# A change to a kernel

A Trainium2 kernel in raw Bass. Each change is traced through the code before it is run; then its result is given, and at the end why.

## The inputs

From the reference program:

~~~python
kernel_name = 'mk_decoder_postln_d1_seqx_r4_22a964'
~~~

The reference program's inputs, by name, type and shape:

~~~text
x: float32 [32, 256, 256]
ctx_1024: float32 [32, 120, 256]
L0_attn_latent_w: float32 [256, 72]
L0_attn_latent_b: float32 [72]
L0_attn_Wd_w: float32 [16, 256, 72]
L0_attn_Wd_b: float32 [16, 72]
L0_attn_out_w: float32 [1152, 256]
L0_attn_out_b: float32 [256]
L0_xattn_Wq: float32 [256, 16, 64]
L0_xattn_Wk: float32 [256, 16, 64]
L0_xattn_Wv: float32 [256, 16, 64]
L0_xattn_Wo: float32 [16, 64, 256]
L0_ffn_gate_w: float32 [16, 256]
L0_ffn_Wg: float32 [16, 512, 256]
L0_ffn_Wu: float32 [16, 512, 256]
L0_ffn_Wd: float32 [16, 256, 512]
L0_ffn_Ws_g: float32 [512, 256]
L0_ffn_Ws_u: float32 [512, 256]
L0_ffn_Ws_d: float32 [256, 512]
~~~

## The kernel

This version passes the check below. Parts that the changes do not touch are left out, as marked.

~~~python
from contextlib import ExitStack
import numpy as np
import concourse.bass as bass
from concourse import mybir
F32 = mybir.dt.float32
F32R = mybir.dt.float32r
U32 = mybir.dt.uint32
ALU = mybir.AluOpType
ACT = mybir.ActivationFunctionType
AXIS = mybir.AxisListType
P = 128
B, T, C = 32, 256, 256
H, L = 16, 72
S, DH = 120, 64
E, F = 16, 512
CAP = int(T * 2.0 / E)
KC = C // P
TT = T // P
NP = H // 2
# ... lines 20 to 22 left out
FT = F // P
KS = E * CAP // P
# ... lines 25 to 34 left out
CROSS_SCALE = float(DH) ** -0.5
# ... lines 36 to 42 left out
def upto(J, g, per=1, more=0):
    return J * (BODY * per) + (per * (g + 1) + more)
def upto_seq(J, b, per=1, more=0):
# ... lines 46 to 53 left out
    for J in range(first):
# ... lines 55 to 57 left out
    for J in range(end, after):
# ... lines 59 to 67 left out
class Alloc:
    def __init__(self, nc, ctx, tag):
        self.nc, self.ctx, self.tag, self.sems = nc, ctx, tag, []
        ctx.callback(self.clear)
    def sb(self, name, shape, dt=F32):
        return self.ctx.enter_context(self.nc.sbuf_tensor(f"{self.tag}_{name}", shape, dt))
    def split(self, name, shape):
        return self.sb(name + "_hi", shape, F32R), self.sb(name + "_lo", shape, F32R)
    def sem(self, name):
        self.sems.append(self.nc.alloc_semaphore(name=f"{self.tag}_{name}"))
        return self.sems[-1]
    def clear(self):
        self.nc.clear_and_free_semaphores(self.sems)
# ... lines 81 to 87 stand in the diff
        lw_hi, lw_lo = al.split("lw", [P, KC, P])
        ow = al.sb("ow", [P, 2, H * C], F32R)
        qbias, lbias, obias = al.sb("qbias", [P, H]), al.sb("lbias", [P, 1]), al.sb("obias", [P, C])
# ... lines 91 to 94 left out
        x_hi, x_lo = al.split("xT", [P, 2, KC, T])
# ... lines 96 to 98 left out
        kv_hi, kv_lo = al.split("kv", [P, 2, TT, P])
        q_hi, q_lo = al.split("q", [P, RING, 2, T])
# ... lines 101 to 115 left out
        w_in, w_hi, w_lo, const = al.sem("w_in"), al.sem("w_hi"), al.sem("w_lo"), al.sem("const")
# ... lines 117 to 138 left out
        block = ctx.enter_context(nc.Block())
        @block.sync
        def _(sp):
            sp.dma_start(wd_raw[:], d["wd"].rearrange("(k p) n -> p k n", p=P)).then_inc(w_in, 16)
            sp.dma_start(lw_raw[:], d["lw"].rearrange("(k p) n -> p k n", p=P)).then_inc(w_in, 16)
            sp.dma_start(qbias[:], d["qbias"]).then_inc(w_in, 16)
            sp.dma_start(lbias[:], d["lbias"]).then_inc(w_in, 16)
            def body(J):
                for i in range(2):
# ... lines 148 to 151 left out
                        sp.dma_start(x_res[:, i], d["x"][J * 2 + i].rearrange("(t p) c -> p t c", p=P)).then_inc(res_in[i], 16)
                    if isinstance(J, int) and J == 0 and i == 1:
# ... lines 154 to 159 stand in the diff
                        sp.dma_start(d["x1"][J * 2 + (i - 3)].rearrange("(t p) c -> p t c", p=P), x1[:, k]).then_inc(x1_out[k], 16)
            over_bodies(sp, body, 2, BODIES, BODIES + 2)
# ... lines 162 to 164 left out
        def _(pool):
            pool.memset(mask[:], 0.0).then_inc(const, 1)
            pool.memset(half[:], -0.5).then_inc(const, 1)
            pool.memset(minus_low[:], -1.0).then_inc(const, 1)
            pool.memset(f32(kvT_b[:]), 0.0).then_inc(const, 1)
            pool.wait_ge(const, 4)
            pool.affine_select(out=minus_low[:], in_=minus_low[:], compare_op=ALU.is_ge, fill=0.0, base=-L,
                               pattern=[[0, 1]], channel_multiplier=1).then_inc(const, 1)
            pool.affine_select(out=mask[:, 0], in_=mask[:, 0], compare_op=ALU.is_ge, fill=MASKED, base=0,
                               pattern=[[-1, P]], channel_multiplier=1).then_inc(const, 1)
            pool.affine_select(out=mask[:, 2], in_=mask[:, 2], compare_op=ALU.is_ge, fill=MASKED, base=0,
                               pattern=[[-1, P]], channel_multiplier=1).then_inc(const, 1)
            pool.wait_ge(const, 7)
# ... lines 178 to 215 left out
        def _(pe):
# ... lines 217 to 297 left out
        def _(act):
            act.wait_ge(w_in, 64)
            act.activation(wd_hi[:], wd_raw[:], ACT.Copy).then_inc(w_hi, 1)
            act.activation(lw_hi[:], lw_raw[:], ACT.Copy).then_inc(w_hi, 1)
            def body(J):
                for m in range(BODY):
                    if m % NP == 0 and seq_exists(J, m // NP):
# ... lines 305 to 307 left out
                        act.activation(x_hi[:, b], xT_raw[:, b], ACT.Copy).then_inc(xhi_done, 1)
# ... lines 309 to 327 left out
                    if step_exists(J, g):
# ... lines 329 to 331 left out
                        act.activation(y_hi[:, r].rearrange("l h t -> l (h t)"), PV[:], ACT.Copy).then_inc(yhi_done, 1)
                    g = m - TL
                    if step_exists(J, g):
                        r = g % RING
                        for hh in range(2):
# ... lines 337 to 339 left out
                            act.activation(pT_hi[:, r, hh], TR[hh][:, 0:3 * P], ACT.Copy).then_inc(pThi_done, 1)
                    if m % NP == KV_TR and seq_exists(J, (m - KV_TR) // NP):
# ... lines 342 to 344 left out
                        act.activation(kv_hi[:, b % 2].rearrange("p t l -> p (t l)"), KV[:, T:T + TT * P],
                                       ACT.Copy).then_inc(kvhi_done, 1)
                    g = m - SL
                    if step_exists(J, g):
                        r = g % RING
                        for hh in range(2):
                            for t in range(TT):
# ... lines 352 to 354 left out
                                act.activation(prob[:, r, hh, cols], prob[:, r, hh, cols], ACT.Exp, bias=shift[:, r, n:n + 1],
                                               scale=-1.0, accum_out=total[:, r, n:n + 1]).then_inc(exp_done, 1)
                    if isinstance(J, int) and J == 0 and m < OW_PARTS:
# ... lines 358 to 360 left out
                        act.activation(ow_flat[:, part], ow_raw_flat[:, part], ACT.Copy).then_inc(owhi_done, 1)
            over_bodies(act, body, 1, BODIES, BODIES + 1)
        @block.vector
        def _(dve):
            for n, (lo, hi, raw) in enumerate(((wd_lo, wd_hi, wd_raw), (lw_lo, lw_hi, lw_raw))):
                dve.wait_ge(w_hi, n + 1)
                dve.tensor_tensor(lo[:], raw[:], f32(hi[:]), ALU.subtract).then_inc(w_lo, 1)
            dve.wait_ge(const, 7)
            def body(J):
                for m in range(BODY):
                    if m % NP == 0 and seq_exists(J, m // NP):
                        b = m // NP
                        need(dve, xhi_done, upto_seq(J, b))
                        dve.tensor_tensor(x_lo[:, b], xT_raw[:, b], f32(x_hi[:, b]), ALU.subtract).then_inc(xlo_done, 1)
                    if m % NP == KV_MM and seq_exists(J, (m - KV_MM) // NP):
                        b = (m - KV_MM) // NP
                        need(dve, kvT_done, upto_seq(J, b, 3))
                        dve.tensor_tensor(kvT_b[AT:AT + REST, b % 2], kvT[0:REST, :], f32(kvT_b[0:REST, b % 2]),
                                          ALU.subtract).then_inc(kvTb_done, 1)
# ... lines 380 to 406 left out
                    if step_exists(J, g):
                        r, p = g % RING, g % NP
                        need(dve, qhi_done, upto(J, g, 2))
                        for hh in range(2):
                            h = 2 * p + hh
                            dve.scalar_tensor_tensor(out=q_lo[0:AT, r, hh], in0=Q[0:AT, hh * T:hh * T + T], scalar=qbias[0:AT, h:h + 1],
                                                     in1=f32(q_hi[0:AT, r, hh]), op0=ALU.add, op1=ALU.subtract).then_inc(qlo_done, 1)
                    g = m - PL
                    if step_exists(J, g):
                        r = g % RING
                        need(dve, yhi_done, upto(J, g))
                        dve.tensor_tensor(y_lo[0:AT, r].rearrange("l h t -> l (h t)"), PV[0:AT, :],
                                          f32(y_hi[0:AT, r].rearrange("l h t -> l (h t)")), ALU.subtract).then_inc(ylo_done, 1)
                    g = m - TL
                    if step_exists(J, g):
                        r = g % RING
                        for hh in range(2):
                            need(dve, pThi_done, upto(J, g, 2, hh - 1))
                            dve.tensor_tensor(pT_lo[:, r, hh], TR[hh][:, 0:3 * P], f32(pT_hi[:, r, hh]),
                                              ALU.subtract).then_inc(pTlo_done, 1)
                    if m % NP == KV_TR and seq_exists(J, (m - KV_TR) // NP):
                        b = (m - KV_TR) // NP
                        need(dve, kvhi_done, upto_seq(J, b))
                        dve.tensor_tensor(kv_lo[:, b % 2].rearrange("p t l -> p (t l)"), KV[:, T:T + TT * P],
                                          f32(kv_hi[:, b % 2].rearrange("p t l -> p (t l)")), ALU.subtract).then_inc(kv_done, 1)
                    if m % NP == (NORM + 1) % NP and seq_exists(J, (m - NORM - 1) // NP):
# ... lines 433 to 435 left out
                        for t in range(TT):
                            ins = dve.tensor_scalar(x1[:, b % 2, t], res[:, t], meanvar[:, t, 0:1], rstd[:, t:t + 1],
                                                    ALU.subtract, ALU.mult)
# ... lines 439 to 449 left out
                    if isinstance(J, int) and J == 0 and m < OW_PARTS:
                        part = slice(m * OW_COLS, (m + 1) * OW_COLS)
                        need(dve, owhi_done, m + 1)
# ... lines 453 to 459 stand in the diff
        shapes = {"wq": [P, KC, H * DH], "wk": [P, KC, H * DH], "wv": [P, KC, H * DH], "wo": [P, NP, C]}
        w = {n: al.split(n, shapes[n]) for n in names}
        gate_hi, gate_lo = al.split("gate", [P, KC, E])
        gate_raw = al.sb("gate_raw", [P, KC, E])
# ... lines 464 to 466 left out
        xT_hi, xT_lo = al.split("xT", [P, 2, KC, T])
        cT_raw = al.sb("cT_raw", [P, KC, 2, S])
        cT_hi, cT_lo = al.split("cT", [P, KC, 2, S])
        q_hi, q_lo = al.split("q", [P, RING, T])
# ... lines 471 to 474 left out
        pT_hi, pT_lo = al.split("pT", [S, RING, 2, T])
        c_hi, c_lo = al.split("c", [P, RING, T])
        res = al.sb("res", [P, TT, C])
        stats, meanvar = al.sb("stats", [P, TT, 6]), al.sb("meanvar", [P, TT, 2])
        var_eps, rstd = al.sb("var_eps", [P, TT]), al.sb("rstd", [P, TT])
# ... lines 480 to 491 stand in the diff
        c_in, res_in = al.sem("c_in"), al.sem("res_in")
# ... lines 493 to 510 left out
        block = ctx.enter_context(nc.Block())
        @block.sync
        def _(sp):
            def body(J):
# ... lines 515 to 517 left out
                        sp.dma_start(cT_raw[:, :, i], d["ctxT"][J * 2 + i].rearrange("(k p) s -> p k s", p=P)).then_inc(c_in, 16)
                for i in range(2):
# ... lines 520 to 525 stand in the diff
                    if seq_exists(J, i - 3):
# ... lines 527 to 537 stand in the diff
        @block.gpsimd
        def _(pool):
            pool.memset(half[:], -0.5).then_inc(const, 1)
            zeros = [k_hi[0:DH, :, :, S:2 * S], k_lo[0:DH, :, :, S:2 * S], k_hi[DH:P, :, :, 0:S], k_lo[DH:P, :, :, 0:S],
                     v_hi[:, :, :, DH:2 * DH], v_lo[:, :, :, DH:2 * DH]]
            pool.wait_ge(w_lo, len(names))
            for n, t in enumerate(zeros):
                pool.wait_ge(const, n + 1)
                pool.memset(f32(t), 0.0).then_inc(const, 1)
            pool.wait_ge(const, 7)
# ... lines 548 to 564 left out
        def _(pe):
            first_use = {1: (w_lo, 1), QL: (w_lo, 3), SL: (const, 7), OL: (w_lo, 5)}
            def body(J):
                for m in range(BODY):
# ... lines 569 to 652 left out
                    if m % NP == GATE % NP and seq_exists(J, (m - GATE) // NP):
# ... lines 654 to 656 left out
                        for t in range(TT):
                            tk = slice(t * P, t * P + P)
                            for k in range(KC):
                                mm = three(pe, M[:, t * E:t * E + E], x2T_hi[:, k, tk], x2T_lo[:, k, tk], gate_hi[:, k],
                                           gate_lo[:, k], k == 0, k == KC - 1)
                        mm.then_inc(g_mm, 1)
                    g = m - OL
                    if step_exists(J, g):
# ... lines 665 to 668 left out
                        for t in range(TT):
                            tk = slice(t * P, t * P + P)
                            mm = three(pe, O[:, t * C:t * C + C], c_hi[:, r, tk], c_lo[:, r, tk], w["wo"][0][:, p], w["wo"][1][:, p],
                                       p == 0 and t == 0, p == NP - 1)
                        mm.then_inc(o_mm, 1)
# ... lines 674 to 684 stand in the diff
                        need(act, c_in, J * 32 + 32)
                        need(act, v_mm, J * 4)
                        need(act, k_mm, J * NP)
                        act.activation(cT_hi[:], cT_raw[:], ACT.Copy).then_inc(chi_done, 1)
                    if m % NP == 0 and seq_exists(J, m // NP):
                        b = m // NP
# ... lines 691 to 696 stand in the diff
                        if n == 0:
                            need(act, cx_mm, upto(J, (b - 1) * NP - 1))
                        for hh in range(2):
                            ins = act.activation(v_hi[:, b, n * NP // 2:(n + 1) * NP // 2, hh * 2 * DH:hh * 2 * DH + DH],
                                                 M[0:S, :].rearrange("s (p h k) -> s p h k", h=2, k=DH)[:, :, hh], ACT.Copy)
                        ins.then_inc(vhi_done, 1)
                    g = m - QL
                    if step_exists(J, g):
# ... lines 705 to 707 left out
                        act.activation(q_hi[:, r], Q, ACT.Copy).then_inc(qhi_done, 1)
# ... lines 709 to 718 left out
                    if step_exists(J, g):
# ... lines 720 to 722 left out
                        act.activation(c_hi[:, r], CX[:, 0:T], ACT.Copy).then_inc(cxhi_done, 1)
                    g = m - TL
                    if step_exists(J, g):
# ... lines 726 to 728 left out
                        act.activation(pT_hi[:, r].rearrange("s h t -> s (h t)"), TR[0:S, :], ACT.Copy).then_inc(pThi_done, 1)
                    if m % NP == X2T % NP and seq_exists(J, (m - X2T) // NP):
# ... lines 731 to 733 left out
                        act.activation(x2T_hi[:].rearrange("p k t -> p (k t)"), XT[:], ACT.Copy).then_inc(x2Thi_done, 1)
                    if m % NP == GATE % NP and seq_exists(J, (m - GATE) // NP):
                        b = (m - GATE) // NP
                        need_alone(act, g_mm, upto_seq(J, b), spare_act)
                        act.activation(logits[:, J * 2 + b].rearrange("p t e -> p (t e)"), M[:, 0:TT * E], ACT.Copy).then_inc(g_done, 1)
# ... lines 739 to 746 left out
                                act.activation(prob[:, r, t, hh], SC[g % 2][:, n * S:n * S + S], ACT.Exp, bias=shift[:, r, n:n + 1],
                                               accum_out=total[:, r, n:n + 1]).then_inc(exp_done, 1)
# ... lines 749 to 761 stand in the diff
                        need(dve, chi_done, J + 1)
                        dve.tensor_tensor(cT_lo[:], cT_raw[:], f32(cT_hi[:]), ALU.subtract).then_inc(clo_done, 1)
                    if m % NP == 0 and seq_exists(J, m // NP):
                        b = m // NP
# ... lines 766 to 771 stand in the diff
                        for hh in range(2):
                            at = (slice(None), b, slice(n * NP // 2, (n + 1) * NP // 2), slice(hh * 2 * DH, hh * 2 * DH + DH))
                            ins = dve.tensor_tensor(v_lo[at], M[0:S, :].rearrange("s (p h k) -> s p h k", h=2, k=DH)[:, :, hh],
                                                    f32(v_hi[at]), ALU.subtract)
# ... lines 776 to 794 left out
                    if step_exists(J, g):
# ... lines 796 to 799 left out
                        dve.tensor_tensor(q_lo[:, r], Q, f32(q_hi[:, r]), ALU.subtract).then_inc(qlo_done, 1)
# ... lines 801 to 808 left out
                    if step_exists(J, g):
                        r = g % RING
                        need(dve, cxhi_done, upto(J, g))
                        dve.tensor_tensor(c_lo[:, r], CX[:, 0:T], f32(c_hi[:, r]), ALU.subtract).then_inc(cxlo_done, 1)
                    g = m - TL
                    if step_exists(J, g):
                        r = g % RING
                        need(dve, pThi_done, upto(J, g))
                        dve.tensor_tensor(pT_lo[:, r].rearrange("s h t -> s (h t)"), TR[0:S, :],
                                          f32(pT_hi[:, r].rearrange("s h t -> s (h t)")), ALU.subtract).then_inc(pTlo_done, 1)
# ... lines 819 to 836 left out
                    if m % NP == X2T % NP and seq_exists(J, (m - X2T) // NP):
                        b = (m - X2T) // NP
                        need(dve, x2Thi_done, upto_seq(J, b))
                        dve.tensor_tensor(x2T_lo[:].rearrange("p k t -> p (k t)"), XT[:],
                                          f32(x2T_hi[:].rearrange("p k t -> p (k t)")), ALU.subtract).then_inc(x2Tlo_done, 1)
            over_bodies(dve, body, 1, BODIES, BODIES + 1)
def route(nc, bank, ident, logits, index_col, weight_col, token_of, ahead, d):
    with ExitStack() as ctx:
        al = Alloc(nc, ctx, "rt")
# ... lines 846 to 853 left out
        soft, exp_done = al.sem("soft"), al.sem("exp_done")
# ... lines 855 to 861 stand in the diff
        @block.sync
# ... lines 863 to 868 stand in the diff
                pool.iota(first_token[:, q], pattern=[[T * GB, NG], [T * Q4, GB // Q4]], base=T * q, channel_multiplier=0,
                          allow_small_or_imprecise_dtypes=True).then_inc(const, 1)
            for e in range(2):
                pool.wait_ge(ahead.whi_done, e + 1)
                for part in range(N_W // 512):
# ... lines 874 to 879 stand in the diff
            act.activation(ex[:], ex[:], ACT.Exp).then_inc(exp_done, 1)
# ... lines 881 to 886 stand in the diff
                               bank[3][0:CAP].rearrange("c (b k q) -> c q b k", k=KS, q=Q4)[:, q], ACT.Copy).then_inc(weights_done, 1)
        @block.tensor
        def _(pe):
            pe.wait_ge(soft, 5)
            for g in range(NG):
                for t in range(TT):
                    at = (g % 2) * T + t * P
                    mm = pe.transpose(bank[g // 2][:, at:at + P], score[:, t, g * P:g * P + P], ident[:])
# ... lines 895 to 897 left out
            for g in range(NG):
                mm = pe.transpose(bank[3][0:CAP, g * P:g * P + P], value[:, g], ident[:])
# ... lines 900 to 905 left out
        def _(dve):
# ... lines 907 to 909 left out
            dve.tensor_tensor(ex[:], rows_of, bc(best[:]), ALU.subtract).then_inc(soft, 1)
# ... lines 911 to 920 left out
            for n in range(NG // 2):
                dve.wait_ge(s_tr, n + 1)
                dve.tensor_copy(left[:, 2 * n:2 * n + 2].rearrange("p g t -> p (g t)"), bank[n][:]).then_inc(left_done, 1)
# ... lines 924 to 938 left out
            dve.wait_ge(const, Q4)
            for q in range(Q4):
                dve.tensor_tensor(token_of[q * CAP:(q + 1) * CAP].rearrange("c e (g h) -> c g h e", g=NG),
                                  bank[2][0:CAP].rearrange("c (g h q e) -> c q g h e", g=NG, q=Q4, e=E)[:, q],
                                  first_token[:, q].rearrange("c g (h o) -> c g h o", o=1).broadcast_to([CAP, NG, GB // Q4, E]),
                                  ALU.add).then_inc(col_done, 1)
            for q in range(Q4):
                dve.tensor_copy(index_col[q * CAP:(q + 1) * CAP].rearrange("c b k o -> c b (k o)"),
                                bank[2][0:CAP].rearrange("c (b k q) -> c q b k", k=KS, q=Q4)[:, q]).then_inc(col_done, 1)
# ... lines 948 to 952 left out
WG, WU, WD = slice(0, KC * F), slice(KC * F, 2 * KC * F), slice(2 * KC * F, 2 * KC * F + FT * C)
class ExpertWeights:
    def __init__(self, al):
        self.w_raw = al.sb("w_raw", [P, 2, N_W])
# ... lines 957 to 962 stand in the diff
                     d[name][e].rearrange("(k p) n -> p k n", p=P)).then_inc(ahead.w_in[i], 16)
def experts(nc, bank, ident, token_of, ahead, d):
    with ExitStack() as ctx:
        al = Alloc(nc, ctx, "ex")
        w_raw, w_hi, w_lo, w_in, whi_done, wlo_done = (
            ahead.w_raw, ahead.w_hi, ahead.w_lo, ahead.w_in, ahead.whi_done, ahead.wlo_done)
        tokens = al.sb("tokens", [P, 2, GATHERS], U32)
        x_raw = al.sb("x_raw", [P, 2, TILES, C])
        x_hi, x_lo = al.split("x", [P, 2, KC, CHUNK])
        act_g = al.sb("act_g", [P, 2, CHUNK])
        hid = al.sb("hid", [P, 2, CHUNK])
        h_hi, h_lo = al.split("h", [P, 2, FT, CHUNK])
# ... lines 975 to 983 left out
        def n_of(J, n, per=1, more=0):
# ... lines 985 to 992 left out
        def _(sp):
# ... lines 994 to 1010 left out
        def _(pool):
# ... lines 1012 to 1026 left out
        def _(pe):
            def body(J):
                for m in range(XBODY):
# ... lines 1030 to 1039 left out
                    if exists(J, n):
# ... lines 1041 to 1043 left out
                        wg, wu = [(weights(w_hi, e, part, F), weights(w_lo, e, part, F)) for part in (WG, WU)]
# ... lines 1045 to 1057 left out
                    if exists(J, n):
# ... lines 1059 to 1062 left out
                        wd = weights(w_hi, e, WD, C), weights(w_lo, e, WD, C)
# ... lines 1064 to 1072 left out
        def _(act):
            def body(J):
                for m in range(XBODY):
                    n = m
                    if exists(J, n):
                        i, e = n % 2, n // CHUNKS
                        if n % CHUNKS == 0 and not (isinstance(J, int) and J == 0):
                            need(act, w_in[e], J * 48 + 48)
                            need(act, d_mm, n_of(J, (e - 1) * CHUNKS - 1, 2))
                            act.activation(w_hi[:, e], w_raw[:, e], ACT.Copy).then_inc(whi_done, 1)
# ... lines 1083 to 1088 left out
                    if exists(J, n):
                        i = n % 2
                        need(act, d_mm, n_of(J, n - 2, 2))
                        for f in range(FT + 1):
# ... lines 1093 to 1096 left out
                            if f > 0:
                                need(act, hid_done, n_of(J, n, FT, f - FT))
                                act.activation(h_hi[:, i, f - 1], hid[:, (f - 1) % 2], ACT.Copy).then_inc(hhi_done, 1)
                    n = m - DL
                    if exists(J, n):
# ... lines 1102 to 1104 left out
                        act.activation(out[:, i, 0:2].rearrange("p t f -> p (t f)"), DB[0][:], ACT.Copy).then_inc(act_out, 1)
            over_bodies(act, body, 1, XBODIES, XBODIES + 1)
        @block.vector
        def _(dve):
            def body(J):
                for m in range(XBODY):
                    n = m
                    if exists(J, n):
                        i, e = n % 2, n // CHUNKS
                        if n % CHUNKS == 0 and not (isinstance(J, int) and J == 0):
                            need(dve, whi_done, J * 2 + e + 1)
                            dve.tensor_tensor(w_lo[:, e], w_raw[:, e], f32(w_hi[:, e]), ALU.subtract).then_inc(wlo_done, 1)
# ... lines 1117 to 1121 left out
                    if exists(J, n):
                        i = n % 2
                        for f in range(FT + 1):
                            if f < FT:
                                need(dve, u_mm, n_of(J, n, FT, f - FT + 1))
                                need(dve, gelu_done, n_of(J, n, FT, f - FT + 1))
                                need(dve, hhi_done, n_of(J, n, FT, f - FT - 1))
                                need(dve, hlo_done, n_of(J, n, FT, f - FT - 1))
                                dve.tensor_tensor(hid[:, f % 2], act_g[:, f % 2], UB[f % 2][:], ALU.mult).then_inc(hid_done, 1)
                            if f > 0:
                                need(dve, hhi_done, n_of(J, n, FT, f - FT))
                                dve.tensor_tensor(h_lo[:, i, f - 1], hid[:, (f - 1) % 2], f32(h_hi[:, i, f - 1]),
                                                  ALU.subtract).then_inc(hlo_done, 1)
                    n = m - DL
                    if exists(J, n):
                        i = n % 2
                        need(dve, d_mm, n_of(J, n, 2))
# ... lines 1139 to 1151 stand in the diff
        x_res = al.sb("x_res", [P, TT, C])
        xT_hi, xT_lo = al.split("xT", [P, 2, KC, T])
        eo_raw = al.sb("eo_raw", [P, 2, KS, C])
        eo_hi, eo_lo = al.split("eo", [P, 2, KS, C])
# ... lines 1156 to 1158 left out
        h_hi, h_lo = al.split("h", [P, 2, FT, T])
        res = al.sb("res", [P, TT, C])
        stats, meanvar = al.sb("stats", [P, TT, 6]), al.sb("meanvar", [P, TT, 2])
# ... lines 1162 to 1168 stand in the diff
        res_in = al.sem("res_in")
        x_tr, xThi_done, xTlo_done = al.sem("x_tr"), al.sem("xThi_done"), al.sem("xTlo_done")
# ... lines 1171 to 1177 left out
        FP = FT // 2
# ... lines 1179 to 1187 stand in the diff
                        need(sp, x_tr, upto_seq(J, i - 2))
                        sp.dma_start(x_raw[:, i], d["x2"][J * 2 + i].rearrange("(t p) c -> p t c", p=P)).then_inc(x_in[i], 16)
# ... lines 1190 to 1204 left out
        def _(pool):
            pool.iota(token_row[:], pattern=[[1, T]], base=0, channel_multiplier=0,
                      allow_small_or_imprecise_dtypes=True).then_inc(const, 1)
            pool.memset(half[:], -0.5).then_inc(const, 1)
            pool.wait_ge(const, 2)
# ... lines 1210 to 1212 left out
                        need(pool, ve_done, upto_seq(J, m - NL))
                        pool.tensor_tensor(rstd[:], var_eps[:], half[:], ALU.pow).then_inc(rstd_done, 1)
# ... lines 1215 to 1221 stand in the diff
                        need(pe, x_in[m], J * 16 + 16)
                        need(pe, xTlo_done, upto_seq(J, m - 1))
                        for k in range(KC):
                            for t in range(TT):
                                mm = pe.transpose(XT[:, k * T + t * P:k * T + t * P + P], x_raw[:, m, t, k * P:k * P + P], ident[:])
                        mm.then_inc(x_tr, 1)
                    b = m - GL
                    if seq_exists(J, b):
                        i = b % 2
                        need(pe, xTlo_done, upto_seq(J, b))
                        for fp in range(FP):
                            for to, w, read, mmd in ((GB[fp], wg, gelu_done, g_mm), (UB[fp], wu, hid_done, u_mm)):
# ... lines 1234 to 1241 left out
                    if seq_exists(J, b):
# ... lines 1243 to 1247 left out
                        for t in range(TT):
                            ts = slice(t * P, t * P + P)
                            to = DB[i][:, t * C:t * C + C]
                            for f in range(FT):
                                three(pe, to, h_hi[:, i, f, ts], h_lo[:, i, f, ts], wd[0][:, f], wd[1][:, f], f == 0, False)
# ... lines 1253 to 1255 left out
                                               skip_group_check=True)
                        mm.then_inc(d_mm, 1)
# ... lines 1258 to 1266 stand in the diff
                        need(act, x_tr, upto_seq(J, m))
                        need(act, u_mm, upto_seq(J, m - 2, FP))
                        act.activation(xT_hi[:, m].rearrange("p k t -> p (k t)"), XT[:], ACT.Copy).then_inc(xThi_done, 1)
                    b = m - GL
                    if seq_exists(J, b):
# ... lines 1272 to 1278 left out
                        for k in range(KS):
                            act.activation(eo_hi[:, i, k], eo_raw[:, i, k], ACT.Copy,
                                           scale=weight_col[:, J * 2 + b, k]).then_inc(eohi_done, 1)
                        for fp in range(FP):
                            need(act, hid_done, upto_seq(J, b, FP, fp - FP + 1))
                            act.activation(h_hi[:, i, 2 * fp:2 * fp + 2], hid[:, fp], ACT.Copy).then_inc(hhi_done, 1)
# ... lines 1285 to 1294 stand in the diff
                    if seq_exists(J, m):
                        need(dve, xThi_done, upto_seq(J, m))
                        dve.tensor_tensor(xT_lo[:, m].rearrange("p k t -> p (k t)"), XT[:],
                                          f32(xT_hi[:, m].rearrange("p k t -> p (k t)")), ALU.subtract).then_inc(xTlo_done, 1)
# ... lines 1299 to 1314 left out
                    if seq_exists(J, b):
# ... lines 1316 to 1327 left out
                        for k in range(KS):
                            need(dve, eohi_done, upto_seq(J, b, KS, k - KS + 1))
                            dve.scalar_tensor_tensor(out=eo_lo[:, i, k], in0=eo_raw[:, i, k], scalar=weight_col[:, J * 2 + b, k],
                                                     in1=f32(eo_hi[:, i, k]), op0=ALU.mult, op1=ALU.subtract).then_inc(eolo_done, 1)
                        for fp in range(FP):
                            need(dve, hhi_done, upto_seq(J, b, FP, fp - FP + 1))
                            dve.tensor_tensor(h_lo[:, i, 2 * fp:2 * fp + 2], hid[:, fp], f32(h_hi[:, i, 2 * fp:2 * fp + 2]),
                                              ALU.subtract).then_inc(hlo_done, 1)
# ... lines 1336 to 1344 left out
def program(nc, d):
    with ExitStack() as ctx:
        al = Alloc(nc, ctx, "all")
        bank = [ctx.enter_context(nc.psum_tensor(f"bank{i}", [P, 512], F32)) for i in range(8)]
        ident = al.sb("ident", [P, P])
        logits = al.sb("logits", [P, B, TT, E])
        token_of = al.sb("token_of", [P, E, GATHERS], U32)
        index_col = al.sb("index_col", [P, B, KS, 1])
        weight_col = al.sb("weight_col", [P, B, KS, 1])
        made = al.sem("made")
        with nc.Block() as block:
            @block.gpsimd
            def _(pool):
                pool.memset(ident[:], 0.0).then_inc(made, 1)
                pool.wait_ge(made, 1)
# ... lines 1360 to 1372 stand in the diff
    def a(name):
# ... lines 1374 to 1378 left out
    ow = a("L0_attn_out_w").reshape(H, L, C).transpose(1, 0, 2).reshape(L, H * C)
    laid = {
        "x": a("x"), "xT": t("x"), "ctxT": t("ctx_1024"),
        "wd": again(a("L0_attn_Wd_w").transpose(1, 0, 2), 2).reshape(C, H * P),
        "lw": again(a("L0_attn_latent_w"), 1),
        "ow_a": again(ow, 0),
        "ow_b": np.concatenate((ow, np.zeros((AT - L, H * C), ow.dtype), ow[:REST], np.zeros((P - AT - REST, H * C), ow.dtype))),
        "qbias": again(t("L0_attn_Wd_b"), 0), "lbias": again(a("L0_attn_latent_b").reshape(L, 1), 0),
        "obias": np.broadcast_to(a("L0_attn_out_b"), (P, C)),
        "wq": a("L0_xattn_Wq").reshape(C, H * DH), "wk": a("L0_xattn_Wk").reshape(C, H * DH),
# ... lines 1389 to 1404 left out
~~~

## The check

Each version is built for the chip and then run in the instruction-level simulator with its race detector on. The run must end, and the outputs must be finite and agree with the reference within bounds. A version can fail by a data race, a semaphore race, a deadlock, NaN or inf, wrong values, a read of memory that it has not written, or a refusal by the build. The simulator fills memory that was never written with NaN and refuses most reads of bytes that still belong to an earlier tile.

## Change 1, to the kernel above

~~~diff
--- before.py
+++ after.py
@@ -81,7 +81,7 @@
         self.nc.all_engine_barrier()
 def f32(ap):
     return ap.bitcast(F32)
-def self_attention(nc, bank, ident, d):
+def self_attention(nc, bank, ident, wv_raw, wv_in, d):
     with ExitStack() as ctx:
         al = Alloc(nc, ctx, "sa")
         wd_hi, wd_lo = al.split("wd", [P, KC, H * P])
@@ -154,6 +154,7 @@
                         sp.dma_start(ow_raw[:, 0], d["ow_a"]).then_inc(ow_in, 16)
                         sp.dma_start(ow_raw[:, 1], d["ow_b"]).then_inc(ow_in, 16)
                         sp.dma_start(obias[:], d["obias"]).then_inc(ow_in, 16)
+                        sp.dma_start(wv_raw[:], d["wv"].rearrange("(k p) n -> p k n", p=P)).then_inc(wv_in, 16)
                     if seq_exists(J, i - 3):
                         k = (i - 3) % 2
                         need(sp, x1_done, upto_seq(J, i - 3))
@@ -453,7 +454,7 @@
                         dve.scalar_tensor_tensor(out=ow_flat[:, part], in0=f32(ow_flat[:, part]), scalar=minus_low[:, 0:1],
                                                  in1=ow_raw_flat[:, part], op0=ALU.mult, op1=ALU.add).then_inc(ow_done, 1)
             over_bodies(dve, body, 1, BODIES, BODIES + 1)
-def cross_attention(nc, bank, ident, logits, d):
+def cross_attention(nc, bank, ident, logits, wv_raw, wv_in, d):
     with ExitStack() as ctx:
         al = Alloc(nc, ctx, "ca")
         names = ("wv", "wq", "wk", "wo")
@@ -480,12 +481,13 @@
         x2 = al.sb("x2", [P, 2, TT, C])
         x2T_hi, x2T_lo = al.split("x2T", [P, KC, T])
         with ExitStack() as first:
-            raw = first.enter_context(nc.sbuf_tensor("ca_raw", [P, len(names), KC * H * DH], F32))
+            raw = [wv_raw[:].rearrange("p k n -> p (k n)")] + [
+                first.enter_context(nc.sbuf_tensor(f"ca_{n}_raw", [P, KC * H * DH], F32))[:] for n in names[1:]]
         k_hi, k_lo = al.split("k", [P, 2, NP, 2 * S])
         v_hi, v_lo = al.split("v", [S, 2, NP, 3 * DH])
         SC, QK, TR, CX, O, XT, M = bank[0:2], *bank[2:8]
         Q, K = QK[:, 0:T], QK[:, T:T + 2 * S]
-        w_in = [al.sem(f"{n}_in") for n in names]
+        w_in = [wv_in] + [al.sem(f"{n}_in") for n in names[1:]]
         w_hi, w_lo, const = al.sem("w_hi"), al.sem("w_lo"), al.sem("const")
         gate_in = al.sem("gate_in")
         x_in = [al.sem(f"x_in{i}") for i in range(2)]
@@ -520,6 +522,12 @@
                     if seq_exists(J, i):
                         need(sp, x_tr, upto_seq(J, i - 2))
                         sp.dma_start(x_raw[:, i], d["x1"][J * 2 + i].rearrange("(t p) c -> p t c", p=P)).then_inc(x_in[i], 16)
+                    if isinstance(J, int) and J == 0:
+                        for n in (1, 2) if i == 0 else (3,):
+                            src = d[names[n]].rearrange("(k p) n -> p k n", p=P) if n < 3 else d[names[n]].rearrange("p (k n) -> p k n", k=NP)
+                            sp.dma_start(raw[n].rearrange("p (k n) -> p k n", k=shapes[names[n]][1]), src).then_inc(w_in[n], 16)
+                        if i == 1:
+                            sp.dma_start(gate_raw[:], d["gate"].rearrange("(k p) e -> p k e", p=P)).then_inc(gate_in, 16)
                     if seq_exists(J, i - 2):
                         need(sp, o_read, upto_seq(J, i - 3))
                         sp.dma_start(x_res[:], d["x1"][J * 2 + (i - 2)].rearrange("(t p) c -> p t c", p=P)).then_inc(res_in, 16)
@@ -527,11 +535,6 @@
                         k = (i - 3) % 2
                         need(sp, x2_done, upto_seq(J, i - 3))
                         sp.dma_start(d["x2"][J * 2 + (i - 3)].rearrange("(t p) c -> p t c", p=P), x2[:, k]).then_inc(x2_out[k], 16)
-                if isinstance(J, int) and J == 0:
-                    for n, name in enumerate(names):
-                        src = d[name].rearrange("(k p) n -> p k n", p=P) if name != "wo" else d[name].rearrange("p (k n) -> p k n", k=NP)
-                        sp.dma_start(raw[:, n].rearrange("p (k n) -> p k n", k=shapes[name][1]), src).then_inc(w_in[n], 16)
-                    sp.dma_start(gate_raw[:], d["gate"].rearrange("(k p) e -> p k e", p=P)).then_inc(gate_in, 16)
             over_bodies(sp, body, 2, BODIES, BODIES + 2)
             for i in range(2):
                 sp.wait_ge(x2_out[i], 16 * BODIES)
@@ -674,11 +677,11 @@
             over_bodies(pe, body, 1, BODIES, BODIES + 1)
         @block.scalar
         def _(act):
-            for n, name in enumerate(names):
+            def split(n):
                 act.wait_ge(w_in[n], 16)
-                act.activation(w[name][0][:].rearrange("p k n -> p (k n)"), raw[:, n], ACT.Copy, scale=CROSS_SCALE if name == "wq" else 1.0).then_inc(w_hi, 1)
-            act.wait_ge(gate_in, 16)
-            act.activation(gate_hi[:], gate_raw[:], ACT.Copy).then_inc(w_hi, 1)
+                act.activation(w[names[n]][0][:].rearrange("p k n -> p (k n)"), raw[n], ACT.Copy,
+                               scale=CROSS_SCALE if names[n] == "wq" else 1.0).then_inc(w_hi, 1)
+            split(0)
             def body(J):
                 for m in range(BODY):
                     if m == 0 and seq_exists(J, 0):
@@ -691,6 +694,13 @@
                         need(act, x_tr, upto_seq(J, b))
                         need(act, q_mm, upto(J, (b - 1) * NP - 1))
                         act.activation(xT_hi[:, b].rearrange("p k t -> p (k t)"), XT[:], ACT.Copy).then_inc(xThi_done, 1)
+                    if isinstance(J, int) and J == 0 and m == 0:
+                        split(1)
+                        split(2)
+                    if isinstance(J, int) and J == 0 and m == 2:
+                        split(3)
+                        act.wait_ge(gate_in, 16)
+                        act.activation(gate_hi[:], gate_raw[:], ACT.Copy).then_inc(w_hi, 1)
                     if m % NP in (1, 2) and seq_exists(J, m // NP):
                         b, n = m // NP, m % NP - 1
                         need(act, v_mm, upto_seq(J, b, 2, n - 1))
@@ -749,13 +759,12 @@
             over_bodies(act, body, 1, BODIES, BODIES + 1)
         @block.vector
         def _(dve):
-            for n, name in enumerate(names):
+            def split(n):
                 dve.wait_ge(w_hi, n + 1)
-                hi, lo = (t[:].rearrange("p k n -> p (k n)") for t in w[name])
-                dve.scalar_tensor_tensor(out=lo, in0=raw[:, n], scalar=CROSS_SCALE if name == "wq" else 1.0, in1=f32(hi),
+                hi, lo = (t[:].rearrange("p k n -> p (k n)") for t in w[names[n]])
+                dve.scalar_tensor_tensor(out=lo, in0=raw[n], scalar=CROSS_SCALE if names[n] == "wq" else 1.0, in1=f32(hi),
                                          op0=ALU.mult, op1=ALU.subtract).then_inc(w_lo, 1)
-            dve.wait_ge(w_hi, 5)
-            dve.tensor_tensor(gate_lo[:], gate_raw[:], f32(gate_hi[:]), ALU.subtract).then_inc(w_lo, 1)
+            split(0)
             def body(J):
                 for m in range(BODY):
                     if m == 0 and seq_exists(J, 0):
@@ -766,6 +775,13 @@
                         need(dve, xThi_done, upto_seq(J, b))
                         dve.tensor_tensor(xT_lo[:, b].rearrange("p k t -> p (k t)"), XT[:],
                                           f32(xT_hi[:, b].rearrange("p k t -> p (k t)")), ALU.subtract).then_inc(xTlo_done, 1)
+                    if isinstance(J, int) and J == 0 and m == 0:
+                        split(1)
+                        split(2)
+                    if isinstance(J, int) and J == 0 and m == 2:
+                        split(3)
+                        dve.wait_ge(w_hi, 5)
+                        dve.tensor_tensor(gate_lo[:], gate_raw[:], f32(gate_hi[:]), ALU.subtract).then_inc(w_lo, 1)
                     if m % NP in (1, 2) and seq_exists(J, m // NP):
                         b, n = m // NP, m % NP - 1
                         need(dve, vhi_done, upto_seq(J, b, 2, n - 1))
@@ -855,7 +871,7 @@
         s_tr, left_done = al.sem("s_tr"), al.sem("left_done")
         top, found, as_float = al.sem("top"), al.sem("found"), al.sem("as_float")
         i_tr, v_tr, col_done, weights_done = al.sem("i_tr"), al.sem("v_tr"), al.sem("col_done"), al.sem("weights_done")
-        const = al.sem("const")
+        const, split_done = al.sem("const"), al.sem("split_done")
         block = ctx.enter_context(nc.Block())
         def bc(ap):
             return ap.rearrange("p (n o) -> p n o", o=1).broadcast_to([P, ap.shape[1], E])
@@ -863,6 +879,8 @@
         def _(sp):
             for e in range(2):
                 load_expert(sp, ahead, e, d, e)
+            for (raw, _, _), name in zip(ahead.shared, ("sg", "su", "sd")):
+                sp.dma_start(raw[:], d[name].rearrange("(k p) n -> p k n", p=P)).then_inc(ahead.shared_in, 16)
         @block.gpsimd
         def _(pool):
             for q in range(Q4):
@@ -874,6 +892,9 @@
                     at = slice(part * 512, part * 512 + 512)
                     ins = pool.tensor_tensor(ahead.w_lo[:, e, at], ahead.w_raw[:, e, at], f32(ahead.w_hi[:, e, at]), ALU.subtract)
                 ins.then_inc(ahead.wlo_done, 1)
+            for n, (raw, hi, lo) in enumerate(ahead.shared):
+                pool.wait_ge(ahead.shared_hi, n + 1)
+                pool.tensor_tensor(lo[:], raw[:], f32(hi[:]), ALU.subtract).then_inc(split_done, 1)
         @block.scalar
         def _(act):
             act.wait_ge(soft, 2)
@@ -881,6 +902,9 @@
             for e in range(2):
                 act.wait_ge(ahead.w_in[e], 48)
                 act.activation(ahead.w_hi[:, e], ahead.w_raw[:, e], ACT.Copy).then_inc(ahead.whi_done, 1)
+            act.wait_ge(ahead.shared_in, 48)
+            for raw, hi, _ in ahead.shared:
+                act.activation(hi[:], raw[:], ACT.Copy).then_inc(ahead.shared_hi, 1)
             act.wait_ge(v_tr, 1)
             for q in range(Q4):
                 act.activation(weight_col[q * CAP:(q + 1) * CAP].rearrange("c b k o -> c b (k o)"),
@@ -957,6 +981,9 @@
         self.w_hi, self.w_lo = al.split("w", [P, 2, N_W])
         self.w_in = [al.sem(f"w_in{i}") for i in range(2)]
         self.whi_done, self.wlo_done = al.sem("whi_done"), al.sem("wlo_done")
+        self.shared = [(al.sb(n + "_raw", [P, k, KC * F // k]), *al.split(n, [P, k, KC * F // k]))
+                       for n, k in (("sg", KC), ("su", KC), ("sd", FT))]
+        self.shared_in, self.shared_hi = al.sem("shared_in"), al.sem("shared_hi")
 def load_expert(sp, ahead, i, d, e):
     for part, name, inner in ((WG, "eg", F), (WU, "eu", F), (WD, "ed", C)):
         sp.dma_start(ahead.w_raw[:, i, part].rearrange("p (k n) -> p k n", n=inner),
@@ -1139,13 +1166,10 @@
                         need(dve, stored[i], (J * (8 * XBODY) + 16 * (n // 2)))
                         dve.tensor_copy(out[:, i, 2:4].rearrange("p t f -> p (t f)"), DB[1][:]).then_inc(dve_out, 1)
             over_bodies(dve, body, 1, XBODIES, XBODIES + 1)
-def combine(nc, bank, ident, index_col, weight_col, d):
+def combine(nc, bank, ident, index_col, weight_col, shared, d):
     with ExitStack() as ctx:
         al = Alloc(nc, ctx, "co")
-        names = ("sg", "su", "sd")
-        w_raw = [al.sb(n + "_raw", [P, KC * F]) for n in names]
-        wg, wu = al.split("sg", [P, KC, F]), al.split("su", [P, KC, F])
-        wd = al.split("sd", [P, FT, C])
+        wg, wu, wd = ((hi, lo) for _, hi, lo in shared)
         token_row = al.sb("token_row", [P, T])
         half = al.sb("half", [P, TT])
         x_raw = al.sb("x_raw", [P, 2, TT, C])
@@ -1162,7 +1186,7 @@
         var_eps, rstd = al.sb("var_eps", [P, TT]), al.sb("rstd", [P, TT])
         y = al.sb("y", [P, 2, TT, C])
         XT, GB, UB, DB = bank[0], bank[1:3], bank[3:5], bank[5:7]
-        w_in, w_hi, w_lo, const = al.sem("w_in"), al.sem("w_hi"), al.sem("w_lo"), al.sem("const")
+        const = al.sem("const")
         x_in = [al.sem(f"x_in{i}") for i in range(2)]
         eo_in = [al.sem(f"eo_in{i}") for i in range(2)]
         y_out = [al.sem(f"y_out{i}") for i in range(2)]
@@ -1179,9 +1203,6 @@
         block = ctx.enter_context(nc.Block())
         @block.sync
         def _(sp):
-            for n, name in enumerate(names):
-                sp.dma_start(w_raw[n][:].rearrange("p (k n) -> p k n", k=KC if name != "sd" else FT),
-                             d[name].rearrange("(k p) n -> p k n", p=P)).then_inc(w_in, 16)
             def body(J):
                 for i in range(2):
                     if seq_exists(J, i):
@@ -1215,7 +1236,6 @@
             over_bodies(pool, body, 2, BODIES, BODIES + 2)
         @block.tensor
         def _(pe):
-            pe.wait_ge(w_lo, 3)
             def body(J):
                 for m in range(2):
                     if seq_exists(J, m):
@@ -1258,9 +1278,6 @@
             over_bodies(pe, body, 2, BODIES, BODIES + 2)
         @block.scalar
         def _(act):
-            act.wait_ge(w_in, 48)
-            for n, w in enumerate((wg, wu, wd)):
-                act.activation(w[0][:].rearrange("p k n -> p (k n)"), w_raw[n][:], ACT.Copy).then_inc(w_hi, 1)
             def body(J):
                 for m in range(2):
                     if seq_exists(J, m):
@@ -1285,10 +1302,6 @@
             over_bodies(act, body, 2, BODIES, BODIES + 2)
         @block.vector
         def _(dve):
-            for n, w in enumerate((wg, wu, wd)):
-                dve.wait_ge(w_hi, n + 1)
-                dve.tensor_tensor(w[1][:].rearrange("p k n -> p (k n)"), w_raw[n][:], f32(w[0][:].rearrange("p k n -> p (k n)")),
-                                  ALU.subtract).then_inc(w_lo, 1)
             dve.wait_ge(const, 2)
             def body(J):
                 for m in range(2):
@@ -1360,13 +1373,16 @@
                 pool.affine_select(out=ident[:], in_=ident[:], compare_op=ALU.not_equal, fill=1.0, base=0,
                                    pattern=[[-1, P]], channel_multiplier=1).then_inc(made, 1)
                 pool.wait_ge(made, 2)
-        self_attention(nc, bank, ident, d)
-        cross_attention(nc, bank, ident, logits, d)
+        with ExitStack() as attention:
+            early = Alloc(nc, attention, "early")
+            wv_raw, wv_in = early.sb("wv_raw", [P, KC, H * DH]), early.sem("wv_in")
+            self_attention(nc, bank, ident, wv_raw, wv_in, d)
+            cross_attention(nc, bank, ident, logits, wv_raw, wv_in, d)
         with ExitStack() as moe:
             ahead = ExpertWeights(Alloc(nc, moe, "ahead"))
             route(nc, bank, ident, logits, index_col, weight_col, token_of, ahead, d)
             experts(nc, bank, ident, token_of, ahead, d)
-        combine(nc, bank, ident, index_col, weight_col, d)
+            combine(nc, bank, ident, index_col, weight_col, ahead.shared, d)
 def kernel(**inputs):
     import concourse.bacc as bacc
     from concourse.bass_utils import run_bass_kernel_spmd
~~~

### Trace

1. Hunks in order.
- `self_attention` gains `wv_raw, wv_in`; SP at J=0, i=1 loads `d["wv"]` there.
- `cross_attention`: `raw` becomes a list. Entry 0 is `wv_raw`, entries 1..3 are three tensors in the `first` scope. `w_in[0]` is `wv_in`.
- SP of cross attention: wq and wk load at i=0, wo and gate at i=1; the old block is removed.
- ACT and DVE: `split(0)` before the body, `split(1)` and `split(2)` at m=0, `split(3)` and gate at m=2.
- `route`: SP loads sg, su, sd (`shared_in`), ACT makes the hi parts (`shared_hi`), Pool the lo parts (`split_done`).
- `ExpertWeights`: nine new tensors, two semaphores.
- `combine`: its loads, splits and `pe.wait_ge(w_lo, 3)` go; it takes `ahead.shared`.
- `program`: `early` scope; `combine` moves inside `moe`.

2. Who writes `wv_raw` before it is read? SP writes [P, 2, 1024] in self attention, +16 on `wv_in`. ACT runs `act.wait_ge(w_in[0], 16)`, and only one DMA increments that semaphore, so 16 means all landed. DVE reads it after `dve.wait_ge(w_hi, 1)`. The scope `early` encloses both calls, so neither the memory nor the semaphore is released between them.

3. Shapes. `d["wv"]` has C=256 rows, so k=2, n=1024, which matches. `raw[n]` is an AP of [P, 2048]; wq and wk view it with k=2, wo with k=8, n=256. The n=3 source uses `"p (k n) -> p k n"`, as before.

4. Does the SP order block? At J=0, i=0: `x_raw`, wq, wk. At i=1 `need(sp, x_tr, upto_seq(0, -1))` asks for nothing positive; then `x_raw`, wo, gate. `seq_exists(0, i-2)` and `seq_exists(0, i-3)` fail at J=0. ctxT loads come earlier. No load waits for a consumer of a weight.

5. PE waits on weights: `first_use = {1: (w_lo, 1), QL: (w_lo, 3), SL: (const, 7), OL: (w_lo, 5)}`. `w_lo` reaches 1 from `split(0)`, 3 from m=0, 4 and 5 from m=2. All DVE increments are in program order, so 3 means wv, wq, wk. V uses wv, the Q/K product wq and wk, O uses wo. The gate product needs x2, which follows O, so 5 covers gate too. The PE lines for V and K are left out; the dictionary puts them at 1 and QL.

6. Can PE and DVE wait on each other? ACT at m=0 waits for `c_in` and `x_tr`, which PE gives at m=0 without weights. ACT at m=1 waits for `v_mm`, which needs `w_lo` 1, already given. At m=2 ACT waits for DMAs before the V eviction; DVE then waits for `w_hi` 4 and 5. The key 1 is distinct from QL; QL is at least 2, and SL is later. Pool makes const 1, then runs `pool.wait_ge(w_lo, 4)` and makes const 1+6=7. PE needs 7 only at SL, and m=2 of ACT and DVE needs nothing from PE at SL. The cycle does not exist.

7. The overlay is the delicate part. The `first` tensors are 8192 B each: wq 0..8192, wk 8192..16384, wo 16384..24576 from the stack top. After the release, `k_hi` takes 2*8*240*4 = 15360 B, `k_lo` 15360..30720, and `v_hi` starts at 30720. Does ACT's V eviction at m=1 destroy wo before `split(3)` reads it at m=2? 30720 is above 24576, so V misses it. Under the old 32768 B layout it would have touched wo's tail.

8. `k_hi` covers wq and most of wk. ACT writes it after the K product, which waits for `w_lo` 3, and that implies both ACT's and DVE's reads of wq and wk. `k_lo` covers wo. Pool's zeros wait for `w_lo` 4. DVE's own `k_lo` writes come at m >= QL >= 2, later in the body than `split(3)`. ACT's read of wo is covered by `dve.wait_ge(w_hi, 4)`. DVE's own read of wo precedes its write on the same engine; the wait chain through K covers only `w_lo` 3. Is engine order enough for a write after a read? The Trainium skill's SBUF and Vector pages call the queue strict FIFO and warn of read-after-write; the next op not held may start early. Between them stand `gate_lo` and the V subtractions, with a wait on `khi_done`, itself after ACT's later work. A stale read of wo is physically out of reach, but the closure leans on in-order execution, so some risk stays.

9. Pool's zeros of `v_hi[:, :, :, 64:128]` run beside ACT's writes to 0:64 and 128:192: disjoint bytes. The K zeros and K halves are also disjoint.

10. `route`. ACT waits for `shared_in` 48, the sum of all three DMAs, then increments `shared_hi` three times; Pool waits for 1, 2, 3. Pool operands are SBUF, f32 in, F32R out, as in its expert split. sg is [P, 2, 512], sd [P, 4, 256]; sources 256 and 512 rows match. ACT delays `weights_done`, but Pool does not depend on it, nor the loads on ACT.

11. `combine` lost `w_lo` 3. Who orders Pool's `lo` writes before PE reads them? `split_done` is never waited for. The writes lie in the route block; combine follows its end, the `clear` with `all_engine_barrier()`, and all of experts. Route itself reads `logits`, whose last ACT write in cross attention has no visible DVE wait, across the same kind of block end. The clear of `split_done` sits after the block too. PE in combine still waits for `x_in` and `xTlo_done`.

12. Does anything overwrite `shared`? It stays allocated until `moe` exits, and combine is now inside.

13. Space. ahead: w 3*24576 = 73728 B, shared 9*4096 = 36864 B. Experts adds about 72 KiB: near 185 KiB with the globals. Combine adds roughly 80 KiB to 108: near 193 KiB. Both are under about 208 KiB. Attention grows by 8 KiB in both phases; `RING` and several tensors are left out, so those totals cannot be formed.

14. Weighing. No fault is found. The riskiest new access is `split(3)` reading wo at m=2 while V is already being written; 24576 < 30720 closes it, and `w_hi` 4 plus DVE order closes `k_lo`. Remaining doubts are the DVE write-after-read on wo and the unseen SBUF total. The forecast is a pass.

Verdict before the run: it passes the check (chance of passing: 70 in 100).

### Result

The version failed with a data race.

~~~text
RaceCondition: Single-core race (core 0)
WRITE(ca_k_lo) without proper synchronization with prior op READ(ca_wo_raw) which is DVE instruction #3982, but this WRITE is only synchronized with DVE instructions through #3981.
Prior Instruction I-7377 : DVE TensorScalarPtr wait:S[ca_w_hi]>=4 out=[dt.float32r@ca_wo_lo_set:[[2048, 128], [1, 2048]]] in=[dt.float32@ca_wo_raw_set:[[2048, 128], [1, 2048]], 1, dt.float32@ca_wo_hi_set:[[2048, 128], [1, 2048]]] op0=AluOpType.mult reverse0=False op1=AluOpType.subtract reverse1=False apply_transpose=False is_tensor_scalar_addr=False is_scalar_tensor_tensor=True is_tensor_tensor_scan=False negate_second_output=False  update:S[ca_w_lo]++1
Current Instruction I-7386 : DVE TensorTensor out=[dt.float32r@ca_k_lo_set:[[3840, 64], [1920, 2], [1, 120]]] in=[dt.float32@bank2_set+256:[[512, 64], [1, 240]], dt.float32@ca_k_hi_set:[[3840, 64], [1920, 2], [1, 120]]] op=AluOpType.subtract 
~~~

## Trying a fix

Step 8 found the pair: instruction #3982, `split(3)` on DVE, reads `ca_wo_raw`; I-7386 writes `ca_k_lo` over it, synchronized only through #3981. Its `w_lo` increment, the fourth, is never awaited by DVE. A wait for 4 right after `split(3)` precedes every `k_lo` write there.

~~~diff
--- before.py
+++ after.py
@@ -781,4 +781,5 @@
                     if isinstance(J, int) and J == 0 and m == 2:
                         split(3)
+                        dve.wait_ge(w_lo, 4)
                         dve.wait_ge(w_hi, 5)
                         dve.tensor_tensor(gate_lo[:], gate_raw[:], f32(gate_hi[:]), ALU.subtract).then_inc(w_lo, 1)
~~~

Only DVE raises `w_lo`, once per split, so 4 means that the read of wo has completed, and the gate increment comes after the wait. DVE waits for work it has already issued, so no cycle arises; no memory is added. The wq and wk reads are covered by the chain through `w_lo` 3. What remains is a later fault that the first one hid, above all the unawaited `split_done` before combine. Chance of passing: 84 in 100.

The patched version passed the check.

The pass confirms that the reported race was the missing wait on `w_lo` 4; the patched version was not run on a chip. The patch cures the fault and keeps the moved split, but `gate_lo` and the V subtractions behind it now wait for `split(3)` to complete. "precedes every `k_lo` write there" and the chain covering wq and wk rest on left-out lines. The unawaited `split_done` raised nothing.

## Why change 1 failed

Program order on Vector does not count for this race detector, as the message shows: a wait or an explicit drain must cover the read. Before the change every split preceded the body, so `clo_done` and `xTlo_done` rose after them, and the K product likely waits on these.

On a chip harm is unlikely: the skill's PSUM page calls the queue strict FIFO. The Vector page's measured hazard is read-after-write, so this write-after-read stays open.

The trace in hindsight. Step 8 had the pair and the gap, "the wait chain through K covers only `w_lo` 3", and then asked "Is engine order enough for a write after a read?", an argument about the chip applied to a race detector. The deciding question was which semaphore wait before the `k_lo` write implies `w_lo` 4, and none was printed for DVE. The printed `pool.wait_ge(w_lo, len(names))` orders Pool, not DVE's own write.

Comparing places would have shown the loss: the old split loop stood ahead of `cT_lo` and `xT_lo`, the new `split(3)` behind them. Step 14 repeats the error with "`w_hi` 4 plus DVE order closes `k_lo`"; `w_hi` 4 covers only ACT's read.

Step 8 also names a `khi_done` wait that no printed line shows, and the strict FIFO rule that it credits to the SBUF and Vector pages is found on the PSUM and TensorE pages. Step 13 gives totals for experts and combine although `CHUNK`, `TILES` and several tensors are not printed, so those sums are estimates. Steps 5 and 7 hold on recount. The patched version adds the one wait that step 8 lacked.

To carry over. When a prologue read of a buffer whose bytes are later reused moves into the loop body, recheck which semaphore wait or explicit drain before the overwriting instruction covers that read, even when reader and writer share the Vector engine; for this race detector queue order alone does not order two such Vector instructions.
